# A change to a kernel

A Trainium2 kernel in Tile for eight cores. Each change is traced through the code before it is run; then its result is given, and at the end why.

## The inputs

From the reference program:

~~~python
kernel_name = 'mk_prb_d1_jaxref_r4_2107a5'
_drawn_inputs = setup_float32
def setup_float32(seed: int=0):
    np.random.seed(seed)
    _w = jnp.asarray
    def _L0_attn_setup():
        import jax, jax.numpy as jnp
        import numpy as np
        DIM = 256
        HEADS = 16
        HEAD_DIM = DIM // HEADS
        DECAY = 0.95
        EPS = 1e-05
        def _decay_mask(S, dtype):
            idx = jnp.arange(S)
            diff = (idx[:, None] - idx[None, :]).astype(jnp.float32)
            mask = jnp.where(diff >= 0, jnp.exp(diff * np.log(DECAY)), 0.0)
            return mask.astype(dtype)
        key = jax.random.key(0)
        ks = jax.random.split(key, 11)
        B, S, D = (2, 512, DIM)
        s = 1.0 / np.sqrt(D)
        inp = {'x': jax.random.normal(ks[0], (B, S, D), dtype=jnp.float32), 'Wq': jax.random.normal(ks[1], (D, D), dtype=jnp.float32) * s, 'bq': jnp.zeros((D,), jnp.float32), 'Wk': jax.random.normal(ks[2], (D, D), dtype=jnp.float32) * s, 'bk': jnp.zeros((D,), jnp.float32), 'Wv': jax.random.normal(ks[3], (D, D), dtype=jnp.float32) * s, 'bv': jnp.zeros((D,), jnp.float32), 'Wo': jax.random.normal(ks[4], (D, D), dtype=jnp.float32) * s, 'bo': jnp.zeros((D,), jnp.float32), 'gamma': jnp.ones((D,), jnp.float32), 'beta': jnp.zeros((D,), jnp.float32)}
        return inp
    _L0_attn_in = _L0_attn_setup()
    def _L0_ffn_setup():
        import jax, jax.numpy as jnp
        import numpy as np
        NUM_EXPERTS = 8
        EXPERT_CAPACITY = 2.0
        key = jax.random.key(0)
        k1, k2, k3, k4 = jax.random.split(key, 4)
        B, T, C, H, E = (4, 1024, 256, 1024, NUM_EXPERTS)
        x = jax.random.normal(k1, (B, T, C), jnp.float32)
        gate_w = jax.random.normal(k2, (C, E), jnp.float32) * 0.02
        w1 = jax.random.normal(k3, (E, C, H), jnp.float32) * 0.02
        w2 = jax.random.normal(k4, (E, H, C), jnp.float32) * 0.02
        return {'x': x, 'gate_w': gate_w, 'w1': w1, 'w2': w2}
    _L0_ffn_in = _L0_ffn_setup()
    _d = {'L0_attn_x': _L0_attn_in['x'], 'L0_attn_Wq': _L0_attn_in['Wq'], 'L0_attn_bq': _L0_attn_in['bq'], 'L0_attn_Wk': _L0_attn_in['Wk'], 'L0_attn_bk': _L0_attn_in['bk'], 'L0_attn_Wv': _L0_attn_in['Wv'], 'L0_attn_bv': _L0_attn_in['bv'], 'L0_attn_Wo': _L0_attn_in['Wo'], 'L0_attn_bo': _L0_attn_in['bo'], 'L0_attn_gamma': _L0_attn_in['gamma'], 'L0_attn_beta': _L0_attn_in['beta'], 'L0_ffn_gate_w': _L0_ffn_in['gate_w'], 'L0_ffn_w1': _L0_ffn_in['w1'], 'L0_ffn_w2': _L0_ffn_in['w2']}
    _x0 = _d['L0_attn_x']
    _d['L0_attn_x'] = jax.random.normal(jax.random.fold_in(jax.random.key(0), 1), (32, 512, 256), dtype=_x0.dtype)
    del _x0
    return _d
def setup_float32(seed=0):
    import zlib
    import numpy as np
    out = dict(_drawn_inputs(seed))
    spreads = {'L0_attn_bq': (0.0, 0.1),
     'L0_attn_bk': (0.0, 0.1),
     'L0_attn_bv': (0.0, 0.1),
     'L0_attn_bo': (0.0, 0.8),
     'L0_attn_gamma': (1.0, 0.2),
     'L0_attn_beta': (0.0, 0.1)}
    factors = {'L0_ffn_gate_w': 3.37, 'L0_ffn_w1': 2.975, 'L0_ffn_w2': 2.904}
    for name, (base, spread) in spreads.items():
        noise = np.random.default_rng([zlib.crc32(name.encode()), seed]).standard_normal(out[name].shape)
        drawn = base * np.exp(spread * noise) if base else spread * noise
        out[name] = jnp.asarray(drawn.astype(out[name].dtype))
    for name, factor in factors.items():
        out[name] = (out[name] * factor).astype(out[name].dtype)
    return out
def setup_inputs():
    return {k: jnp.asarray(v).astype(jnp.bfloat16) for k, v in setup_float32(0).items()}
~~~

## The kernel

This version passes the check below.

~~~python
import numpy as np
import concourse.bass as bass
from concourse import mybir
from concourse.libnrt import (
    PhysicalAddress,
    get_dma_mask_from_physical,
    logical_to_physical_core_id,
)
FP32 = mybir.dt.float32
BF16 = mybir.dt.bfloat16
FP16 = mybir.dt.float16
U16 = mybir.dt.uint16
U32 = mybir.dt.uint32
I32 = mybir.dt.int32
ALU = mybir.AluOpType
ACTF = mybir.ActivationFunctionType
AX = mybir.AxisListType
B = 4
S = 512
D = 256
E = 8
HID = 1024
DECAY = 0.95
EPS = 1e-5
def input_shard_spec():
    return {"L0_attn_x": (("core_a", "core_b", "hbm"), None, None)}
def _constants():
    k = np.arange(128)
    cols = {}
    cols["ident"] = np.eye(128)
    j, i = k[:, None], k[None, :]
    cols["tri"] = np.where(i >= j, DECAY ** (-(j + 1.0)), 0.0)
    blk = (j // 16 == i // 16).astype(np.float64)
    cols["bd"] = blk
    cols["grp"] = blk / 16.0
    cols["l16"] = (j % 16 == i % 16).astype(np.float64)
    cols["gq"] = np.broadcast_to(DECAY ** (i + 1.0), (128, 128))
    cols["rm"] = 2.0 * (j // 16 == np.arange(8)[None, :])
    cols["even"] = ((k // 16) % 2 == 0).astype(np.float64)[:, None]
    cols["odd"] = ((k // 16) % 2 == 1).astype(np.float64)[:, None]
    cols["gk"] = (DECAY ** (127.0 - k))[:, None]
    cols["gj"] = (DECAY ** (-(k + 1.0)))[:, None]
    cols["seg"] = np.where(k % 64 >= 32, 256.0, 0.0)[:, None]
    cols["mhalf"] = np.full((128, 16), -0.5)
    offs, parts, n = {}, [], 0
    for name, a in cols.items():
        offs[name] = (n, n + a.shape[1])
        n += a.shape[1]
        parts.append(a)
    return np.ascontiguousarray(np.concatenate(parts, axis=1).astype(np.float32)), offs
def kernel(tc, ins, outs):
    nc = tc.nc
    out = outs[0]
    x = ins["L0_attn_x"]
    mm = nc.tensor.matmul
    V, A, G, T = nc.vector, nc.scalar, nc.gpsimd, nc.tensor
    table, offs = _constants()
    const_dram = nc.inline_tensor(table, name="kconst")
    from contextlib import ExitStack
    with ExitStack() as es:
        one = es.enter_context(tc.sbuf_pool(name="one", bufs=1))
        wk = es.enter_context(tc.sbuf_pool(name="wk", bufs=2))
        ps = es.enter_context(tc.psum_pool(name="ps", bufs=1))
        dr = es.enter_context(tc.tile_pool(name="dr", bufs=1, space=bass.MemoryType.DRAM))
        recv = dr.tile([B, 7, S, D], BF16, name="recv")
        SCAT = [8, 8, 4, 4]
        NACC = [2, 2, 1, 1]
        accs = [[dr.tile([S, D], FP32, name=f"acc{b}{n}") for n in range(NACC[b])] for b in range(B)]
        cc = es.enter_context(tc.collective(replica_groups=[list(range(8))], shared_outs=[recv[:]], sems=7))
        xs = []
        for b in range(B):
            t = one.tile([128, 4, D], BF16, name=f"x{b}")
            nc.sync.dma_start(out=t[:], in_=x[b].rearrange("(c p) d -> p c d", p=128))
            xs.append(t)
        gate = one.tile([128, 2, E], BF16, name="gate")
        nc.sync.dma_start(out=gate[:], in_=ins["L0_ffn_gate_w"].rearrange("(k p) e -> p k e", p=128))
        cst = one.tile([128, table.shape[1]], FP32, name="cst")
        nc.sync.dma_start(out=cst[:], in_=const_dram[:])
        def C(name):
            lo, hi = offs[name]
            return cst[:, lo:hi]
        wq = one.tile([128, 2, D], BF16, name="wq")
        wkv = one.tile([128, 2, 2, D], BF16, name="wkv")
        wo = one.tile([128, 2, D], BF16, name="wo")
        nc.sync.dma_start(out=wq[:], in_=ins["L0_attn_Wq"].rearrange("(k p) d -> p k d", p=128))
        nc.sync.dma_start(out=wkv[:, :, 0, :], in_=ins["L0_attn_Wk"].rearrange("(k p) d -> p k d", p=128))
        nc.sync.dma_start(out=wkv[:, :, 1, :], in_=ins["L0_attn_Wv"].rearrange("(k p) d -> p k d", p=128))
        nc.sync.dma_start(out=wo[:], in_=ins["L0_attn_Wo"].rearrange("(k p) d -> p k d", p=128))
        vec_b = one.tile([128, 5, 2], BF16, name="vec_b")
        for n, key in enumerate(("bq", "bk", "bo", "gamma", "beta")):
            nc.sync.dma_start(out=vec_b[:, n, :], in_=ins["L0_attn_" + key].rearrange("(h p) -> p h", p=128))
        vec = one.tile([128, 5, 2], FP32, name="vec")
        bkv = one.tile([128, 2, D], BF16, name="bkv")
        nc.sync.dma_start(out=bkv[:, 0, :], in_=ins["L0_attn_bk"][:].partition_broadcast(128))
        nc.sync.dma_start(out=bkv[:, 1, :], in_=ins["L0_attn_bv"][:].partition_broadcast(128))
        w1 = one.tile([128, E, 2, HID], BF16, name="w1")
        w2 = one.tile([128, E, 8, D], BF16, name="w2")
        for e in range(E):
            nc.sync.dma_start(out=w1[:, e], in_=ins["L0_ffn_w1"][e].rearrange("(k p) h -> p k h", p=128))
            nc.sync.dma_start(out=w2[:, e], in_=ins["L0_ffn_w2"][e].rearrange("(k p) d -> p k d", p=128))
        zero = wk.tile([128, 4, D], FP32, name="base", bufs=3)
        G.memset(zero[:], 0.0)
        for b in range(B):
            if NACC[b] < 2:
                continue
            nc.sync.dma_start(out=accs[b][1].rearrange("(c p) d -> p c d", p=128), in_=zero[:])
        idb = one.tile([128, 128], BF16, name="idb")
        G.memset(idb[:], 1.0)
        G.affine_select(idb[:], idb[:], [[1, 128]], ALU.is_equal, 0.0, base=0, channel_multiplier=-1)
        warm = one.tile([128, 1], FP32, name="warm")
        V.memset(warm[:], 1.0)
        A.activation(warm[:], warm[:], ACTF.Sqrt)
        eps = one.tile([128, 1], FP32, name="eps")
        V.memset(eps[:], EPS)
        l16 = one.tile([128, 128], FP16, name="l16")
        G.tensor_copy(l16[:], C("l16"))
        tok = one.tile([128, 512], FP16, name="tok")
        G.iota(tok[:], [[1, 512]], base=0, channel_multiplier=0, allow_small_or_imprecise_dtypes=True)
        onesb = one.tile([128, 128], BF16, name="onesb")
        V.memset(onesb[:], 1.0)
        bkm = one.tile([128, 2, 2], FP32, name="bkm")
        bkg = one.tile([128, D], FP32, name="bkg")
        vp_bufs = []
        for n in range(8):
            t = one.tile([128, 8, 3, 16], BF16, name=f"vp{n}")
            G.memset(t[:], 0.0)
            vp_bufs.append(t)
        def mmtile(shape, dt=FP32, tag="mm", bufs=4, name="mmt"):
            return ps.tile(shape, dt, tag=tag, name=name, bufs=bufs)
        st = one.tile([128, 2, 2, B, 6], FP32, name="st")
        mv = one.tile([128, 2, 2, B, 2], FP32, name="mv")
        mvf = mv[:].rearrange("p h s b t -> p (h s b) t")
        sd = one.tile([128, 2, 2, B], FP32, name="sd")
        rstd4 = one.tile([128, 2, 2, B], FP32, name="rstd")
        rstd = rstd4[:].rearrange("p h s b -> p (h s b)")
        nt = one.tile([128, 2, 2, B], FP32, name="nt")
        gp = ps.tile([128, 16, E], FP32, name="gp", tag="o", bufs=2)
        xnT = [None] * B
        xTs = [None] * B
        def raw_transpose(b):
            tp = mmtile([128, 2, S], BF16)
            for k in range(2):
                for c in range(4):
                    T.transpose(tp[:, k, c * 128:(c + 1) * 128], xs[b][:, c, k * 128:(k + 1) * 128], idb[:])
            xT = wk.tile([128, 2, S], BF16, name="ynT")
            A.copy(xT[:], tp[:])
            xTs[b] = xT
        def gates(b):
            for c in range(4):
                sl = (c % 2) * 8 + (c // 2) * 4 + b
                for k in range(2):
                    mm(gp[:, sl, :], xTs[b][:, k, c * 128:(c + 1) * 128], gate[:, k, :], start=k == 0, stop=k == 1)
        def stats(b):
            for c in range(4):
                V.bn_stats(st[:, c % 2, c // 2, b, :], xs[b][:, c, :])
            for c in range(4):
                V.bn_aggr(mv[:, c % 2, c // 2, b, :], st[:, c % 2, c // 2, b, :])
        def rstds(bs):
            r0, n0, v0 = rstd4[:, :, :, bs], nt[:, :, :, bs], mv[:, :, :, bs, 1]
            A.activation(sd[:, :, :, bs], v0, ACTF.Sqrt, bias=eps[:])
            yield
            V.reciprocal(r0, sd[:, :, :, bs])
            V.tensor_tensor(n0, r0, r0, ALU.mult)
            V.scalar_tensor_tensor(n0, v0, EPS, n0, ALU.add, ALU.mult)
            V.tensor_scalar(n0, n0, -0.5, 1.5, ALU.mult, ALU.add)
            V.tensor_tensor(r0, r0, n0, ALU.mult)
            yield
        xns = [None] * B
        def center(b):
            xns[b] = one.tile([128, 4, D], BF16, name=f"xn{b}")
            for c in range(4):
                sl = (c % 2) * 8 + (c // 2) * 4 + b
                V.tensor_scalar(xns[b][:, c, :], xs[b][:, c, :], mvf[:, sl, 0:1], rstd[:, sl:sl + 1],
                                ALU.subtract, ALU.mult)
                yield
        def normalize(b):
            tp2 = mmtile([128, 2, S], BF16, name="tp")
            for k in range(2):
                for c in range(4):
                    T.transpose(tp2[:, k, c * 128:(c + 1) * 128], xns[b][:, c, k * 128:(k + 1) * 128], idb[:])
            t = one.tile([128, S, 2], BF16, name=f"xnT{b}")
            A.copy(t[:].rearrange("p s k -> p k s"), tp2[:])
            xnT[b] = t
        def run(g):
            for _ in g:
                pass
        gsum = one.tile([128, E], FP32, name="gsum")
        ET = mybir.EngineType
        with tc.manual_schedule(engines={ET.PE, ET.DVE, ET.Activation}):
            raw_transpose(0)
            stats(0)
            g0 = rstds(slice(0, 1))
            next(g0)
            raw_transpose(1)
            gates(0)
            stats(1)
            next(g0)
            raw_transpose(2)
            gates(1)
            run(center(0))
            normalize(0)
            stats(2)
            raw_transpose(3)
            gates(2)
            stats(3)
            g1 = rstds(slice(1, 4))
            next(g1)
            gs_ps = mmtile([128, E], tag="o", bufs=2)
            gates(3)
            for k in range(2):
                mm(gs_ps[:], onesb[:], gate[:, k, :], start=k == 0, stop=k == 1)
            A.activation(warm[:], warm[:], ACTF.Exp)
            V.tensor_copy(vec[:], vec_b[:])
            V.tensor_scalar(bkm[:, 0, :], vec[:, 1, :], C("even"), None, ALU.mult)
            V.tensor_scalar(bkm[:, 1, :], vec[:, 1, :], C("odd"), None, ALU.mult)
            V.tensor_scalar(bkg[:], bkv[:, 0, :], C("gk"), None, ALU.mult)
            V.tensor_copy(gsum[:], gs_ps[:])
            next(g1)
        def bc(ap, n):
            return ap.unsqueeze(2).to_broadcast([128, 16, n])
        t1 = one.tile([128, 16, E], FP32, name="t1")
        t2 = one.tile([128, 16, E], FP32, name="t2")
        p = one.tile([128, 16, E], FP32, name="p")
        sm = one.tile([128, 16], FP32, name="sm")
        mean = one.tile([128, 16], FP32, name="mean")
        V.tensor_copy(mean[:], mvf[:, :, 0])
        V.tensor_tensor(t1[:], bc(mean[:], E), gsum[:].unsqueeze(1).to_broadcast([128, 16, E]), ALU.mult)
        V.tensor_tensor(t2[:], gp[:], t1[:], ALU.subtract)
        V.tensor_tensor(t1[:], t2[:], bc(rstd, E), ALU.mult)
        V.tensor_reduce(sm[:], t1[:], axis=AX.X, op=ALU.max)
        V.tensor_tensor(t2[:], t1[:], bc(sm[:], E), ALU.subtract)
        A.activation(t1[:], t2[:], ACTF.Exp)
        A.activation(warm[:], t1[:, 0, 0:1], ACTF.Gelu)
        sm2 = one.tile([128, 16], FP32, name="sm2")
        V.tensor_reduce(sm2[:], t1[:], axis=AX.X, op=ALU.add)
        rc = one.tile([128, 16], FP32, name="rc")
        V.reciprocal(rc[:], sm2[:])
        V.tensor_tensor(p[:], t1[:], bc(rc[:], E), ALU.mult)
        gq4 = C("gq").unsqueeze(1).to_broadcast([128, 4, 128])
        tri4 = C("tri").unsqueeze(1).to_broadcast([128, 4, 128])
        bd2 = C("bd").unsqueeze(1).to_broadcast([128, 2, 128])
        count = [0]
        heads = [None] * B
        def after(inst, earlier, sync):
            kind = mybir.DependencyClass.Sync if sync else mybir.DependencyClass.NoSync
            tc.add_manual_dep(inst.ins, earlier.ins.name,
                              mybir.DependencyInfo(kind, mybir.DependencyReason.DATA), reason="group of array tiles")
        def together(group, ready):
            for inst in ready:
                after(group[0], inst, True)
            for a, b in zip(group, group[1:]):
                after(b, a, False)
        def project(b, light):
            xt = xnT[b]
            q = wk.tile([128, 2, S], BF16, name="q")
            ke = wk.tile([128, 2, S], BF16, name="ke")
            ko = wk.tile([128, 2, S], BF16, name="ko")
            for h in range(2):
                t = mmtile([128, S], name="qk")
                for k in range(2):
                    mm(t[:], wq[:, k, h * 128:(h + 1) * 128], xt[:, :, k], start=k == 0, stop=k == 1)
                V.scalar_tensor_tensor(
                    q[:, h, :].rearrange("p (c i) -> p c i", c=4),
                    t[:].rearrange("p (c i) -> p c i", c=4),
                    vec[:, 0, h:h + 1], gq4, ALU.add, ALU.mult)
                yield
                t = mmtile([128, S], name="qk")
                for k in range(2):
                    mm(t[:], wkv[:, k, 0, h * 128:(h + 1) * 128], xt[:, :, k], start=k == 0, stop=k == 1)
                A.activation(ke[:, h, :], t[:], ACTF.Identity, bias=bkm[:, 0, h:h + 1], scale=C("even"))
                A.activation(ko[:, h, :], t[:], ACTF.Identity, bias=bkm[:, 1, h:h + 1], scale=C("odd"))
            vps, states = [], [None]
            def rows(c):
                cs = slice(c * 128, (c + 1) * 128)
                t = mmtile([128, 2, D], name="kvn")
                lo = 0 if c < 3 else 1
                for k in range(2):
                    mm(t[:, lo:, :], xt[:, cs, k], wkv[:, k, lo:, :], start=k == 0, stop=k == 1 and not light)
                if light:
                    mm(t[:, lo:, :], onesb[0:1, :], bkv[0:1, lo:, :], start=False, stop=True)
                vp = vp_bufs[count[0] % 8]
                count[0] += 1
                vps.append(vp)
                kn = wk.tile([128, D], BF16, name="kn", bufs=3) if c < 3 else None
                if light:
                    A.copy(vp[:, :, 0::2, :], t[:, 1, :].rearrange("p (g t e) -> p g t e", t=2, e=16))
                    if c < 3:
                        A.activation(kn[:], t[:, 0, :], ACTF.Copy, scale=C("gk"))
                else:
                    V.tensor_tensor(
                        vp[:, :, 0::2, :],
                        t[:, 1, :].rearrange("p (g t e) -> p g t e", t=2, e=16),
                        bkv[:, 1, :].rearrange("p (g t e) -> p g t e", t=2, e=16),
                        ALU.add)
                    yield
                    if c < 3:
                        V.scalar_tensor_tensor(kn[:], t[:, 0, :], C("gk"), bkg[:], ALU.mult, ALU.add)
                        yield
                return kn
            def state(c, kn):
                kv = mmtile([128, 2, 128], name="kv")
                for h in range(2):
                    mm(kv[:, h, :], kn[:, h * 128:(h + 1) * 128],
                       vps[c][:, h * 4:h * 4 + 4, 0::2, :], start=True, stop=True)
                new = wk.tile([128, 2, 128], BF16, name="sbd", bufs=6)
                if c == 0:
                    V.tensor_tensor(new[:], kv[:], bd2, ALU.mult)
                    yield
                else:
                    tmp = wk.tile([128, 2, 128], FP32, name="kvm")
                    V.tensor_tensor(tmp[:], kv[:], bd2, ALU.mult)
                    yield
                    V.scalar_tensor_tensor(new[:], states[c][:], float(DECAY ** 128), tmp[:], ALU.mult, ALU.add)
                    yield
                states.append(new)
            nxt = yield from rows(0)
            for c in range(3):
                cur, nxt = nxt, (yield from rows(c + 1))
                yield from state(c, cur)
            heads[b] = (q, ke, ko, vps, states)
        outs_T = [None] * B
        bases = [None] * B
        def attend(b, light, between={}):
            q, ke, ko, vps, states = heads[b]
            aT = wk.tile([128, 2, S], BF16, name="aT")
            outs_T[b] = aT
            tag, nb = ("e", 2) if light else ("mm", 4)
            scored = []
            def scores(c):
                cs = slice(c * 128, (c + 1) * 128)
                sT = wk.tile([128, 4, 4, 128], BF16, name="sT", bufs=3)
                sc = [mmtile([128, 4, 128], name="sc") for _ in range(4)]
                group = []
                for n in range(4):
                    h, par = n // 2, n % 2
                    kk = ko if par else ke
                    for r in range(4):
                        rs = slice(32 * r, 32 * r + 32)
                        group.append(mm(sc[r][:, n, :], kk[rs, h, cs], q[rs, h, cs], start=True, stop=True))
                together(group, scored)
                scored.clear()
                masked = []
                for r in range(4):
                    if not light:
                        scored.append(V.tensor_tensor(sT[:, r], sc[r][:], tri4, ALU.mult))
                        masked.append(scored[-1])
                    else:
                        scored.append(A.activation(sT[:, r], sc[r][:], ACTF.Copy, scale=C("gj")))
                        masked.append(G.affine_select(sT[:, r], sT[:, r], [[0, 4], [1, 128]], ALU.is_ge, 0.0,
                                                      base=0, channel_multiplier=-1))
                return sT, masked
            def values(c, sT, masked):
                cs = slice(c * 128, (c + 1) * 128)
                at = mmtile([128, 2, 128], FP32, tag, nb, "at")
                group = []
                for h in range(2):
                    if c > 0:
                        for r in range(4):
                            rs = slice(32 * r, 32 * r + 32)
                            group.append(mm(at[rs, h, :], states[c][:, h, rs], q[:, h, cs], start=True, stop=False))
                    for par in range(2):
                        for r in range(4):
                            rs = slice(32 * r, 32 * r + 32)
                            w = vps[c][:, h * 4 + r, par:par + 2, :].rearrange("p t e -> p (t e)")
                            group.append(mm(at[rs, h, :], w, sT[:, r, h * 2 + par, :],
                                            start=(c == 0 and par == 0), stop=par == 1))
                together(group, masked)
                A.copy(aT[:, :, cs], at[:])
            nxt = scores(0)
            for c in range(4):
                cur, nxt = nxt, scores(c + 1) if c < 3 else None
                values(c, *cur)
                for f in between.get(c, ()):
                    f()
        def finish(b):
            aT = outs_T[b]
            mv2 = wk.tile([128, 2, 2], FP32, name="mv2")
            yts = []
            for h in range(2):
                t = mmtile([128, S], name="yt")
                for k in range(2):
                    mm(t[:], wo[:, k, h * 128:(h + 1) * 128], aT[:, k, :], start=k == 0, stop=k == 1)
                s6 = wk.tile([128, 6], FP32, name="s6")
                V.bn_stats(s6[:], t[:])
                V.bn_aggr(mv2[:, h, :], s6[:])
                ysb = wk.tile([128, S], FP32, name="ysb", bufs=2)
                A.copy(ysb[:], t[:])
                yts.append(ysb)
            me = wk.tile([128, 2, 2], FP32, name="me")
            sq = wk.tile([128, 2], FP32, name="sq")
            V.tensor_tensor(me[:, 0, :], mv2[:, :, 0], vec[:, 2, :], ALU.add)
            V.tensor_tensor(sq[:], me[:, 0, :], me[:, 0, :], ALU.mult)
            V.tensor_tensor(me[:, 1, :], mv2[:, :, 1], sq[:], ALU.add)
            gps = mmtile([128, 4])
            mm(gps[:], C("grp"), me[:].rearrange("p a b -> p (a b)"), start=True, stop=True)
            gm = wk.tile([128, 2, 2], FP32, name="gm")
            V.tensor_copy(gm[:], gps[:].rearrange("p (a b) -> p a b", a=2))
            gv = wk.tile([128, 2], FP32, name="gv")
            V.tensor_tensor(gv[:], gm[:, 0, :], gm[:, 0, :], ALU.mult)
            V.scalar_tensor_tensor(gv[:], gm[:, 1, :], EPS, gv[:], ALU.add, ALU.subtract)
            gr = wk.tile([128, 2], FP32, name="gr")
            gi = wk.tile([128, 2], I32, name="gi")
            V.tensor_scalar(gi[:], gv[:].bitcast(I32), 1, None, ALU.logical_shift_right)
            V.tensor_scalar(gr[:].bitcast(I32), gi[:], -1.0, float(0x5F3759DF), ALU.mult, ALU.add)
            for _ in range(3):
                gt = wk.tile([128, 2], FP32, name="gt")
                V.tensor_tensor(gt[:], gr[:], gr[:], ALU.mult)
                V.scalar_tensor_tensor(gt[:], gt[:], -0.5, gv[:], ALU.mult, ALU.mult)
                V.scalar_tensor_tensor(gr[:], gt[:], 1.5, gr[:], ALU.add, ALU.mult)
            ga = wk.tile([128, 2], FP32, name="ga")
            gb = wk.tile([128, 2], FP32, name="gb")
            V.tensor_tensor(ga[:], gr[:], vec[:, 3, :], ALU.mult)
            V.tensor_tensor(gb[:], vec[:, 2, :], gm[:, 0, :], ALU.subtract)
            V.tensor_tensor(gb[:], gb[:], ga[:], ALU.mult)
            V.tensor_tensor(gb[:], gb[:], vec[:, 4, :], ALU.add)
            yn = wk.tile([128, 2, S], BF16, name="ynT")
            for h in range(2):
                V.tensor_scalar(yn[:, h, :], yts[h][:], ga[:, h:h + 1], gb[:, h:h + 1], ALU.mult, ALU.add)
            base = wk.tile([128, 4, D], FP32, name="base", bufs=3)
            for j in range(2):
                ob = ps.tile([128, 2, D], FP32, name="ob", tag="o", bufs=2)
                for n in range(4):
                    c, h = 2 * j + n // 2, n % 2
                    mm(ob[:, n // 2, h * 128:(h + 1) * 128], yn[:, h, c * 128:(c + 1) * 128], idb[:],
                       start=n == 0, stop=n == 3, skip_group_check=True)
                V.tensor_tensor(base[:, 2 * j:2 * j + 2, :], ob[:], xs[b][:, 2 * j:2 * j + 2, :], ALU.add)
            if SCAT[b]:
                nc.sync.dma_start(out=accs[b][0].rearrange("(c p) d -> p c d", p=128), in_=base[:])
            bases[b] = base
        att = [project(0, True), center(1), center(2), center(3)]
        def step():
            while att:
                try:
                    next(att[0])
                    return
                except StopIteration:
                    att.pop(0)
        pt_ps = mmtile([64, 2, 128], tag="o", bufs=2)
        pf = p[:].rearrange("p (h s) e -> p h (s e)", h=2)
        for hf in range(2):
            T.transpose(pt_ps[:, hf, :], pf[:, hf, :], C("ident"))
        work = [one.tile([64, 256], FP32, name=f"work{n}") for n in range(3)]
        vals = one.tile([64, 16, 8], FP32, name="vals")
        idxu = one.tile([64, 16, 8], U32, name="idxu")
        idxf = one.tile([64, 16, 8], FP32, name="idxf")
        with tc.manual_schedule(engines={ET.DVE}):
            cur = pt_ps[:].rearrange("p h t -> p (h t)")
            for r in range(16):
                V.max(vals[:, r, :], cur)
                step()
                if r < 15:
                    nxt = work[r % 3][:]
                    V.match_replace(nxt, vals[:, r, :], cur, -1.0)
                V.max_index(idxu[:, r, :], vals[:, r, :], cur)
                cur = nxt
            V.tensor_scalar(idxf[:], idxu[:], C("seg")[0:64], None, ALU.add)
        vf = vals[:].rearrange("p r e -> p (r e)")
        xf = idxf[:].rearrange("p r e -> p (r e)")
        vir = one.tile([64, 2, 128], FP32, name="vir")
        V.tensor_copy(vir[:, 0, :], vf[:, ::-1])
        V.tensor_copy(vir[:, 1, :], xf[:, ::-1])
        mg = mmtile([128, 4, 64], tag="o", bufs=2)
        for n, t in enumerate((vf, xf, vir[:, 0, :], vir[:, 1, :])):
            T.transpose(mg[:, n, :], t, C("ident")[0:64, 0:64])
        ms = one.tile([128, 4, 64], FP32, name="ms")
        V.tensor_copy(ms[:], mg[:])
        va, ia, vb, ib = ms[:, 0, 0:32], ms[:, 1, 0:32], ms[:, 2, 32:64], ms[:, 3, 32:64]
        pv = one.tile([128, 32], FP32, name="pv")
        ix = one.tile([128, 32], FP32, name="ix")
        sel = one.tile([128, 32], FP32, name="sel")
        dif = one.tile([128, 32], FP32, name="dif")
        V.tensor_tensor(sel[:], va, vb, ALU.is_ge)
        V.tensor_tensor(dif[:], ia, ib, ALU.subtract)
        V.tensor_tensor(dif[:], dif[:], sel[:], ALU.mult)
        V.tensor_tensor(ix[:], dif[:], ib, ALU.add)
        V.tensor_tensor(pv[:], va, vb, ALU.max)
        ixu = one.tile([128, 32], U32, name="ixu")
        rr = one.tile([128, 32, 8], FP16, name="rr")
        iw_ps = mmtile([128, 32, 8], tag="o", bufs=2)
        iw = one.tile([128, 32, 8], U16, name="iw")
        for lo, hi in ((0, 8), (8, 32)):
            n = hi - lo
            V.tensor_tensor(
                rr[:, lo:hi, :],
                ix[:, lo:hi].unsqueeze(2).to_broadcast([128, n, 8]),
                C("rm").unsqueeze(1).to_broadcast([128, n, 8]),
                ALU.mult,
            )
            mm(iw_ps[:, lo:hi, :].rearrange("p a b -> p (a b)"), l16[:],
               rr[:, lo:hi, :].rearrange("p a b -> p (a b)"), start=True, stop=True)
            V.tensor_copy(iw[:, lo:hi, :], iw_ps[:, lo:hi, :])
        V.tensor_copy(ixu[:], ix[:])
        outb = [None] * B
        pieces = {0: [(0, 0, 4)], 1: [(1, 0, 4)], 2: [(2, 0, 4)], 3: [(3 + c, c, c + 1) for c in range(4)]}
        out_r = out.rearrange("(c b) t d -> c b t d", b=B)
        def send(b):
            for arm in tc.SwitchCoreId([mybir.EngineType.Pool, mybir.EngineType.SP], n=256):
                rank = arm.logical % 8
                base = arm.logical - rank
                phys = [logical_to_physical_core_id(base + r, arm.node_id_4, trn_type="TRN2") for r in range(8)]
                if rank == 0:
                    if b == 0:
                        cc.wait_entry_barrier(synchronizes=[recv[:]])
                    inc = sum(bin(get_dma_mask_from_physical(phys[r], phys[0])).count("1") for r in range(1, 8))
                    todo = pieces[b] + [None]
                    for i, own in enumerate(todo):
                        if own:
                            _, c0, c1 = own
                            nc.sync.dma_start(
                                out=out_r[0, b, c0 * 128:c1 * 128, :].rearrange("(c p) d -> p c d", p=128),
                                in_=outb[b][:, c0:c1, :])
                        if i:
                            n, c0, c1 = todo[i - 1]
                            src = recv[b, :, c0 * 128:c1 * 128, :]
                            cc.wait_inc(cc.sems[n], inc, acquire=[src])
                            nc.sync.dma_start(out=out_r[1:8, b, c0 * 128:c1 * 128, :], in_=src)
                else:
                    pa = PhysicalAddress.from_phys(phys[0], node_id=arm.node_id_4)
                    mask = get_dma_mask_from_physical(phys[rank], phys[0])
                    for n, c0, c1 in pieces[b]:
                        cc.remote_dma(
                            recv[b, rank - 1, c0 * 128:c1 * 128, :].rearrange("(c p) d -> p c d", p=128),
                            outb[b][:, c0:c1, :],
                            remote_sem=cc.sems[n],
                            pid=pa.pnc, routing_id=pa.rid, dma_engine_mask=mask)
        gathered = []
        RB = 7
        def gather(n):
            for _ in range(n):
                be = len(gathered)
                if be == B * E:
                    return
                xin = wk.tile([128, 128, 2], BF16, name="xin", bufs=16)
                G.indirect_copy(xin[:], xnT[be // E][:], iw[:, be, :], i_know_this_is_slow=True)
                gathered.append(xin)
        def experts(b):
            last = b == B - 1
            xins = gathered[b * E:b * E + E]
            hTs, ys = {}, {}
            scat = SCAT[b]
            def up(e):
                hT = wk.tile([128, 8, 128], BF16, name="hT", bufs=3)
                for half in range(2):
                    hp = ps.tile([128, 4, 128], FP32, name="hp", tag="e", bufs=2)
                    for c in range(4):
                        hc = half * 4 + c
                        for k in range(2):
                            mm(hp[:, c, :], w1[:, e, k, hc * 128:(hc + 1) * 128], xins[e][:, :, k], start=k == 0, stop=k == 1)
                    A.activation(hT[:, half * 4:half * 4 + 4, :], hp[:], ACTF.Gelu)
                hTs[e] = hT
            def down(e):
                yp = ps.tile([128, D], FP32, name="yp", tag="e", bufs=2)
                for hc in range(8):
                    mm(yp[:], hTs[e][:, hc, :], w2[:, e, hc, :], start=hc == 0, stop=hc == 7)
                be = b * E + e
                y = wk.tile([128, D], BF16, name="y", bufs=12)
                if e < scat:
                    A.activation(y[:], yp[:], ACTF.Copy, scale=pv[:, be:be + 1])
                    G.indirect_dma_start(
                        out=accs[b][e % NACC[b]][:, :], out_offset=bass.IndirectOffsetOnAxis(ap=ixu[:, be:be + 1], axis=0),
                        in_=y[:], in_offset=None, compute_op=ALU.add)
                else:
                    A.copy(y[:], yp[:])
                ys[e] = y
            pts = {}
            obs = []
            def spread(e):
                be = b * E + e
                pt = wk.tile([128, S], BF16, name="pt", bufs=4)
                V.tensor_scalar(pt[:], tok[:], ix[:, be:be + 1], pv[:, be:be + 1], ALU.is_equal, ALU.mult)
                pts[e] = pt
            def combine(e):
                if not obs:
                    obs.extend(ps.tile([128, 2, D], FP32, name="ob", tag="o", bufs=2) for _ in range(2))
                spread(e)
                for c in range(4):
                    mm(obs[c // 2][:, c % 2, :], pts[e][:, c * 128:(c + 1) * 128], ys[e][:],
                       start=e == scat and c % 2 == 0, stop=e == E - 1 and c % 2 == 1, skip_group_check=True)
            def read_back():
                t = [wk.tile([128, 4, D], FP32, name="base", bufs=3) for _ in range(NACC[b])]
                for n in range(NACC[b]):
                    (nc.scalar if last else nc.sync).dma_start(out=t[n][:], in_=accs[b][n].rearrange("(c p) d -> p c d", p=128))
                return t
            o = one.tile([128, 4, D], BF16, name=f"outb{b}")
            outb[b] = o
            back = [] if scat else [bases[b]]
            for e in range(E + 2):
                if e < E:
                    up(e)
                if 1 <= e < E + 1:
                    down(e - 1)
                    if not last:
                        gather(1)
                    if not back and (e == RB if last else e == scat):
                        back = read_back()
                        if len(back) > 1 and scat < E:
                            V.tensor_tensor(back[0][:], back[0][:], back[1][:], ALU.add)
                    if b and e == 1:
                        send(b - 1)
                if not last and scat <= e - 2:
                    combine(e - 2)
            if last:
                for e in range(scat, E):
                    spread(e)
                for c in range(4):
                    t = ps.tile([128, D], FP32, name="obc", tag="o", bufs=2)
                    for e in range(scat, E):
                        mm(t[:], pts[e][:, c * 128:(c + 1) * 128], ys[e][:], start=e == scat, stop=e == E - 1)
                    V.tensor_tensor(o[:, c, :], t[:], back[0][:, c, :], ALU.add)
                send(b)
            elif scat < E:
                for j in range(2):
                    V.tensor_tensor(o[:, 2 * j:2 * j + 2, :], obs[j][:], back[0][:, 2 * j:2 * j + 2, :], ALU.add)
            elif len(back) > 1:
                V.tensor_tensor(o[:], back[0][:], back[1][:], ALU.add)
            else:
                V.tensor_copy(o[:], back[0][:])
        for g in att:
            run(g)
        with tc.manual_schedule(engines={ET.Pool}):
            attend(0, True, {2: [lambda: normalize(1)]})
            gather(8)
            run(project(1, False))
            gather(4)
            finish(0)
            attend(1, False)
            normalize(2)
            finish(1)
            experts(0)
            run(project(2, False))
            attend(2, False)
            normalize(3)
            finish(2)
            experts(1)
            run(project(3, False))
            attend(3, False)
            finish(3)
            experts(2)
            experts(3)
~~~

## The check

Each version is built for the chip and then run in the instruction-level simulator with its race detector on. The run must end, and the outputs must be finite and agree with the reference within bounds. A version can fail by a data race, a semaphore race, a deadlock, NaN or inf, wrong values, a read of memory that it has not written, or a refusal by the build. The simulator fills memory that was never written with NaN and refuses most reads of bytes that still belong to an earlier tile. Tile gives a tile its slot at its first write; tiles of one tag take their slots in the order in which the code first writes them, while other ready work may be reordered; a deadlock over slots is found when the kernel is built.

## Change 1, to the kernel above

~~~diff
--- before.py
+++ after.py
@@ -63,8 +63,8 @@
         ps = es.enter_context(tc.psum_pool(name="ps", bufs=1))
         dr = es.enter_context(tc.tile_pool(name="dr", bufs=1, space=bass.MemoryType.DRAM))
         recv = dr.tile([B, 7, S, D], BF16, name="recv")
-        SCAT = [8, 8, 4, 4]
-        NACC = [2, 2, 1, 1]
+        SCAT = [8, 8, 8, 0]
+        NACC = [2, 2, 2, 1]
         accs = [[dr.tile([S, D], FP32, name=f"acc{b}{n}") for n in range(NACC[b])] for b in range(B)]
         cc = es.enter_context(tc.collective(replica_groups=[list(range(8))], shared_outs=[recv[:]], sems=7))
         xs = []
~~~

### Trace

1. The diff has one hunk, two lines.
   - `SCAT = [8, 8, 8, 0]`: batch 2 now scatters all 8 experts and batch 3 scatters none. It touches `finish`, `down`, `combine`, `read_back` and the last-batch tail, with tags "base", "y", "pt" and "o".
   - `NACC = [2, 2, 2, 1]`: `accs[2]` gains a second DRAM tile. `accs[3]` keeps one.

2. Who initialises `accs[2][1]` before the scatter-adds? The start-up loop skips only `NACC[b] < 2`, so b=2 now receives `nc.sync.dma_start(out=accs[b][1]..., in_=zero[:])`. `accs[2][0]` receives `base` in `finish(2)`, because `SCAT[2]` is 8. Each scatter goes to `accs[b][e % NACC[b]]`: even experts to tile 0, odd to tile 1. Both are written first, and Tile orders the accesses to these tiles.

3. Does batch 2 still produce its output? In `experts(2)`, scat=8 and `back=[]`. At e=8, `1 <= e < E + 1` holds, so `down(7)` is traced, then `e == scat` calls `read_back()`. It returns two tiles. `scat < E` is false, so the early add is skipped. `combine` needs `8 <= e - 2`, that is e=10, while the loop ends at e=9. The tail therefore takes `elif len(back) > 1` and writes `o` from `back[0]` plus `back[1]`. Every contribution is counted once, as for batches 0 and 1.

4. Does tag "base" (bufs=3) run out? `finish(3)` writes one base, and with `SCAT[3]` 0 it has no DMA out; `bases[3]` lives until the end. `experts(2)` then needs two for its read-back. That makes three live tiles in three slots, and earlier ones (batch 2's base, batch 1's read-backs) have readers that finish without needing batch 3. It fits.

5. Is `accs[3][0]` read unwritten? In `experts(3)`, `back = [] if scat else [bases[b]]` gives `[bases[3]]`, so `not back` is false at e==RB and `read_back` is never called. With `e < scat` false for every e, no scatter touches it either. The tile is simply unused.

6. Tag "y" (bufs=12): batch 3 now keeps ys[0..7] alive to the end, eight tiles. Earlier y tiles are released once their scatters finish. Eight of twelve fits. All eight go through `A.copy(y[:], yp[:])` unscaled, and `spread` multiplies by `pv`, so the weighting is applied once.

7. Tag "pt" (bufs=4). For the last batch, `for e in range(scat, E): spread(e)` formerly ran e=4..7, four tiles. It now runs e=0..7: eight tiles, all written before the loop over c. No other batch uses pt in this version, because `combine` is never reached in batches 0, 1 and 2.
   - spread(0..3) fill slots 0..3.
   - spread(4) is the fifth first write and needs a slot that pt0, pt1, pt2 or pt3 gives back.

8. Can one of those be released early? Each pt[e] is read by `mm(t[:], pts[e][:, c * 128:(c + 1) * 128], ...)` for c=0,1,2,3. Its release depends on all four accessors. The c=3 matmul of e=0 writes the fourth "obc" tile.

9. Can reordering let c=3, e=0 run first? "obc" has tag "o" with bufs=2. At best c=0 and c=1 own both slots and run e=0..3. Tile c=2 needs a slot held by c=0 or c=1, each freed after its `V.tensor_tensor(o[:, c, :], t[:], ...)`. That add follows the matmul with `stop=e == E - 1`, e=7, which reads pt7. Tile c=3 waits further behind. So pt4 waits for pt0's release, pt0 waits for the c=3 matmul, that waits for slots held by c=0 and c=1, and those wait for pt4..pt7. The cycle closes, and no order of ready work opens it.

10. Remaining places: `send(3)` slices `outb[3]` per c as before, and semaphore indices 3..6 in `pieces` do not depend on SCAT. The extra zero DMA for batch 2 reads `zero` before that slot is reused, an ordering Tile tracks. SBUF growth is nil; DRAM gains one [512, 256] fp32 tile.

11. Weighing: batch 2's path is sound, and batch 3's data path would be numerically complete. The slot cycle on "pt" with "o" holds on every schedule and is met while the kernel is built, ahead of any simulated instruction. The forecast is a deadlock over slots.

Verdict before the run: it deadlocks (chance of passing: 3 in 100).

### Result

The version deadlocked.

~~~text
concourse.bass_interp.DeadlockException: Deadlock detected!
Tile pt_4022 (needed by I-4023, InstTensorScalarPtr from kernel.py::570) is waiting for a slot of tag 'pt' (without tag= or offset=, a tile's tag is its name) of pool 'wk' (bufs=4); all of that tag's slots are held by pt_4014, pt_4016, pt_4018, pt_4020.
Tile obc_4050 (needed by I-4051, InstMatmult from kernel.py::608) is waiting for a slot of tag 'o' of pool 'ps' (bufs=2); all of that tag's slots are held by obc_4030, obc_4040.
If the tiles on a line above must be live at the same time, raise bufs= for their tag or give some of them another tag.
Core 0, ins I-4025, InstTensorScalarPtr from kernel.py::570 deadlocked waiting for instruction I-4023, InstTensorScalarPtr from kernel.py::570 to start in instruction I-4025
Core 0, ins I-4027, InstTensorScalarPtr from kernel.py::570 deadlocked waiting for instruction I-4025, InstTensorScalarPtr from kernel.py::570 to start in instruction I-4027
Core 0, ins I-4035, InstMatmult from kernel.py::608 deadlocked waiting for instruction I-4023, InstTensorScalarPtr from kernel.py::570 to complete in instruction I-4035
Core 0, ins I-4036, InstMatmult from kernel.py::608 deadlocked waiting for instruction I-4025, InstTensorScalarPtr from kernel.py::570 to complete in instruction I-4036
Core 0, ins I-4036, InstMatmult from kernel.py::608 deadlocked waiting for instruction I-4035, InstMatmult from kernel.py::608 to start in instruction I-4036
Core 0, ins I-4037, InstMatmult from kernel.py::608 deadlocked waiting for instruction I-4036, InstMatmult from kernel.py::608 to start in instruction I-4037
Core 0, ins I-4038, InstMatmult from kernels/tile_own_6811c
~~~

## Trying a fix

Steps 7 to 9 hold: pt_4022, the fifth spread, waits for four held "pt" slots while obc_4030 and obc_4040 hold "o". The repair must release each pt before the fifth is needed; eight slots would take scarce SBUF, so batch 3 should use `combine` expert by expert.

~~~diff
--- before.py
+++ after.py
@@ -598,14 +598,9 @@
                     if b and e == 1:
                         send(b - 1)
-                if not last and scat <= e - 2:
+                if scat <= e - 2:
                     combine(e - 2)
             if last:
-                for e in range(scat, E):
-                    spread(e)
                 for c in range(4):
-                    t = ps.tile([128, D], FP32, name="obc", tag="o", bufs=2)
-                    for e in range(scat, E):
-                        mm(t[:], pts[e][:, c * 128:(c + 1) * 128], ys[e][:], start=e == scat, stop=e == E - 1)
-                    V.tensor_tensor(o[:, c, :], t[:], back[0][:, c, :], ALU.add)
+                    V.tensor_tensor(o[:, c, :], obs[c // 2][:, c % 2, :], back[0][:, c, :], ALU.add)
                 send(b)
             elif scat < E:
~~~

Each pt is fully read by its four matmuls before later spreads need its slot. The two `obs` tiles fill both "o" slots, and nothing later asks for one. Each bank is started once, at expert 0, so columns accumulate separately and order over experts is unchanged. No SBUF is added. The remaining risk is a hidden fault in batch 2's wider scatter or the unused `accs[3][0]`; both look sound, so a pass is likely. Chance of passing: 90 in 100.

The patched version passed the check.

The run confirms that the cycle is gone and that `SCAT[3]` at 0 works with four "pt" slots; it was not run on a chip. The patch cures the fault. It gives up the chunk-by-chunk finish: the adds of chunks 0 and 1 of batch 3 now need expert 7's matmuls into `obs[0]`, and those of chunks 2 and 3 its matmuls into `obs[1]`, which are the last matmuls of the batch. In the passing kernel chunk 0's add needed only the matmuls of its own chunk, and the matmuls of the other chunks were still to come. The try passed over eight "pt" slots to spare SBUF.

## Why change 1 failed

The rule, from the check's statement: tiles of one tag that must be live together need as many slots. An expert-by-expert order needs few "pt" slots, since one expert's reads end together; the last batch's chunk-by-chunk order needs one for each unscattered expert. In the passing kernel `range(4, 8)` met `bufs=4` exactly, and that alone protected these lines.

On a chip. The build stops while the instructions are being ordered, so no program exists and nothing reaches a chip.

The trace in hindsight. The forecast was right, and by the true cause. Steps 7 to 9 decided it, and they hold. The failing version's build stopped, so its result leaves untested the numeric claims on batch 2 and the "base" count of steps 3 and 4. The patched version, which keeps that `SCAT` and `NACC`, bears them out in the simulator. Step 6's eight "y" tiles, live to the end, belong to the failing version; in the patched one each `combine` ends the use of its own "y".

To carry over. When a constant lengthens a loop that allocates tiles which a later loop rereads on every pass, count the tiles live together against `bufs=` of their tag, and follow what the rereading loop itself must be given back.
